# A change to a kernel

A Trainium2 kernel in raw Bass. Each change is traced through the code before it is run; then its result is given, and at the end why.

## The inputs

The reference program's inputs, by name, type and shape:

~~~text
x: float32 [8, 512, 32, 32]
L0_conv_Wq: float32 [512, 512]
L0_conv_bq: float32 [512]
L0_conv_Wk: float32 [512, 512]
L0_conv_bk: float32 [512]
L0_conv_Wv: float32 [512, 512]
L0_conv_bv: float32 [512]
L1_conv_weight: float32 [512, 512, 3, 3]
L1_conv_bias: float32 [512]
L1_conv_mask_weight: float32 [512]
L1_conv_filter: float32 [512, 1]
~~~

## The kernel

This version passes the check below. Parts that the changes do not touch are left out, as marked.

~~~python
# ... lines 1 to 4 stand in the diff
F16 = mybir.dt.float16
I32 = mybir.dt.int32
ALU = mybir.AluOpType
ACT = mybir.ActivationFunctionType
AX = mybir.AxisListType
P = 128
B, C, HW = 8, 512, 32
S = HW * HW
NC = C // P
HALF = 512
TOK = 128
D = 64
SEG = C // D
HPI = S // TOK
HPH = HALF // TOK
GRP = 16
WSCALE = 256.0
# ... lines 22 to 27 stand in the diff
UC = 192
UNIT_SLOTS = (1, 2, 4, 5)
UQ = B * len(UNIT_SLOTS)
PAIRS = B // 2
K8 = 2 * NC
PW = HW + 2
TJ = HW // 4
# ... lines 35 to 56 left out
def ring_items(u, nxt, prev, v_units, stat):
    first = sum(MAX_QUOTA[:u])
    tiles = [("max", first + k) for k in range(MAX_QUOTA[u])] if nxt else []
    at = {"a": tiles[0:1], "b": tiles[1:2], "c": tiles[2:]}
# ... lines 61 to 67 left out
    if prev == "direct":
        at["d"] = [x for x in at["d"] if x[0] != "den"]
    return at
# ... lines 71 to 80 stand in the diff
    x1 = nc.dram_tensor("x1_scratch", (B, C, S), F32, kind="Internal").ap()
    u_dram = nc.dram_tensor("u_scratch", (P, NPOS * 2, UQ * UC), F16, kind="Internal").ap()
# ... lines 83 to 88 left out
    with top:
        def sem(name):
            return top.enter_context(nc.semaphore(name))
        def sb(stack, name, shape, dt):
            return stack.enter_context(nc.sbuf_tensor(name, shape, dt))
        cst = sb(top, "cst", [P, C_END], F32)
# ... lines 95 to 101 left out
        rstd = sb(top, "rstd", [P, K8], F32)
        nbias = sb(top, "nbias", [P, K8], F32)
        mxy = sb(top, "mxy", [P, 4, K8], F32)
        mwf = sb(top, "mwf", [P, NC], F32)
# ... lines 106 to 116 left out
        s1 = {n: sem(n) for n in (
            "w_loaded0", "w_loaded1", "w_hi_done", "w_split", "x_loaded", "x_first0", "x_first1", "x_first2",
            "x_first3", "xr_loaded0", "xr_loaded1", "kb_clear", "xn_ready", "xn_hi", "xn_split",
            "qk_ready", "qk_out", "qk_full", "qk_split", "qk_moved", "ring_full", "ring_free",
            "min_done", "shift_sent", "shift_row", "scores_full", "exp_done", "pv_done", "sum0", "sum1",
            "u_in", "u_act", "u_pool",
            "u_out0", "u_out1", "u_out2", "den_full", "pv_out", "den_out", "den_in", "recip_done", "recip_out", "recip_in", "o_done", "resid_done", "x1_stored", "value_out")}
        def statistics(dve, signal, step, cols):
            def chain(ins):
                ins.then_inc(signal, 1)
                step.n += 1
            def sync():
                dve.wait_ge(signal, step.value())
# ... lines 130 to 167 left out
        _, STAT_AGG, STAT_DEV, STAT_STEPS = stat_steps(NC)
        S2_MOM, S2_AGG, S2_DEV, S2_STEPS = stat_steps(K8)
# ... lines 170 to 176 left out
        w_hi = sb(st1, "w_hi", [P, 3, NC, C], F16)
        w_lo = sb(st1, "w_lo", [P, 3, NC, C], F16)
        xn32 = sb(st1, "xn32", [P, HALF], F32)
        xn_hi = sb(st1, "xn_hi", [P, 2, NC, HALF], F16)
# ... lines 181 to 184 left out
        qk32 = sb(st1, "qk32", [P, 2, HALF], F32)
        val, xr, k_a, q_a, k_b, q_b = ([] for _ in range(6))
        for half in range(2):
# ... lines 188 to 191 left out
            own = [(val, "val", [P, HPH, C], F32), (xr, "xr", [P, NC, HALF], F32)] + [
# ... lines 193 to 205 left out
        stage = prob[:].rearrange("p (a k) n -> p a k n", a=2)
        PER_RING = HPI * (16 + 1 + 1) + 2 * HPH + 2
        def tokens(s):
            return s // HPH, slice((s % HPH) * TOK, (s % HPH + 1) * TOK)
        st1.close()
# ... lines 211 to 217 stand in the diff
        v_ring2 = [sb(st2, "v_0", [P, 2, VN], F16)]
        u_slab = [sb(st2, f"u_slab{n}", [P, 2, NC, C], F16) for n in range(3)]
        v_ring2.append(sb(st2, "v_1", [P, 2, VN], F16))
        v_ring2.append(sb(st2, "v_2", [P, 2, VN], F16))
        u_slab.append(sb(st2, "u_slab3", [P, 2, NC, C], F16))
        v_ring2.append(sb(st2, "v_3", [P, 2, VN], F16))
        m_sum = sb(st2, "m_sum", [P, 512], F32)
# ... lines 225 to 230 stand in the diff
        r_row, r_left = (r_mem[:, lo:lo + K8 * RK].rearrange("p (r w) -> p r w", w=TJ + 1) for lo in (0, TJ))
        r_blk = r_mem[:, 0:K8 * RK].rearrange("p (b n) -> p b n", n=BLK)
# ... lines 233 to 240 stand in the diff
        def v_rows(v):
# ... lines 242 to 248 stand in the diff
            return bank[4 * (pos % 2) + co]
        def free_sem(pos):
# ... lines 251 to 256 stand in the diff
            for c in range(NC):
                sp.dma_start(xr[0][:, c], x_img[0][:, c, 0:HALF]).then_inc(s1[f"x_first{c}"], 16)
                sp.dma_start(xs[:, c], x_img[0][:, c, HALF:S]).then_inc(s1[f"x_first{c}"], 16)
            sp.dma_start(cst[:], const).then_inc(s_const, 16)
# ... lines 261 to 269 left out
            def move_qk(which, t, half, first=False):
# ... lines 271 to 276 left out
                for e in range(2):
                    src = slice(e * D, (e + 1) * D)
# ... lines 279 to 307 left out
            def load_x(img, n):
                if n == 0:
                    sp.wait_ge(s1["xn_hi"], 8 * img)
                if n in (1, 2):
                    sp.wait_ge(s_stat, img * STAT_STEPS + NC * n)
                if n == 3:
                    sp.wait_ge(s1["xn_hi"], 8 * img + 4)
                half = n % 2
                sp.dma_start(xs[:], x_img[img][:, :, half * HALF:(half + 1) * HALF]).then_inc(s1["x_loaded"], 16)
# ... lines 317 to 327 stand in the diff
                if n >= NU:
# ... lines 329 to 333 left out
                sp.dma_start(u_slab[n % NU][:].rearrange("p l c n -> p l (c n)"),
                             u_dram[:, 2 * at:2 * at + 2, ky * NC * C:(ky + 1) * NC * C]).then_inc(s2[f"u_loaded{n % NU}"], 16)
            def slot(img, s, prev=True, nxt=True, more=True, ahead=True):
# ... lines 337 to 344 left out
                if s == 3 and more:
# ... lines 346 to 359 stand in the diff
                    move_qk(1, t + 1, 1 - s // HPH)
                if r == 1 and (s < HPH or more):
                    sp.wait_ge(s1["x1_stored"], 16 + 16 * t)
                    if s < HPH:
                        src = x_img[img][:, :, HALF:S]
                    else:
                        src = x_img[img + 1][:, :, 0:HALF]
                    sp.dma_start(xr[1 - s // HPH][:], src).then_inc(s1[f"xr_loaded{1 - s // HPH}"], 16)
                if prev:
# ... lines 369 to 387 stand in the diff
                    store_unit(unit, 0)
                if nxt:
# ... lines 390 to 395 stand in the diff
                    else:
                        store_x1(t - 1, img, 0)
            sp.sem_inc(s1["x1_stored"], 16)
            for n in range(3):
                sp.sem_inc(s1[f"u_out{n}"], 16)
            sp.wait_ge(s1["kb_clear"], 6)
# ... lines 402 to 439 left out
            for pair in range(PAIRS):
                for pos in range(NPOS):
                    for ky in range(3):
# ... lines 443 to 445 left out
                        at = (pos, ky)
# ... lines 447 to 461 left out
                        if pair == 0 and at == (0, 0) or 0 < pair + 1 < PAIRS - 1 and at == (5, 1):
                            nxt = 1 if at == (0, 0) else pair + 2
                            load_tile(nxt, 0)
                            load_tile(nxt, 1)
# ... lines 466 to 477 stand in the diff
                sp.wait_ge(s2[f"y_stored{b}"], 16 * (2 * PAIRS - 1))
                sp.wait_ge(s2[f"tile_stored{b}"], 16)
        @block.tensor
        def _(pe):
# ... lines 482 to 493 left out
            def first_pair_stat(k):
                dst = take()
                pe.wait_ge(s2["stat2_step"], (S2_AGG, S2_DEV)[k])
# ... lines 497 to 503 stand in the diff
                    if which + j > 0:
                        pe.wait_ge(s1["qk_out"], 4 * which + j)
                else:
                    pe.wait_ge(s1["qk_out"], 8 * t + 4 * which + j + 1)
# ... lines 508 to 513 stand in the diff
            def project_value(t, half, g):
                pe.wait_ge(s1["xn_split"], 2 + 4 * (t + 1))
# ... lines 516 to 571 left out
            def slot(img, s, prev=True, nxt=True, more=True):
# ... lines 573 to 575 left out
                proj = r < 3 and (s < HPH or more)
                for u in range(UNITS):
# ... lines 578 to 594 left out
                    if u == 0 and nxt and r == 3:
                        pe.wait_ge(s1["qk_moved"], 192 * (t + 2))
# ... lines 597 to 599 left out
                    if u == 0:
# ... lines 601 to 607 stand in the diff
                        weigh_pair(h - 1, (s - 1) % HPI, SEG // 2 - 1, den_direct(s - 1, more))
                    if u >= 2 and u % 2 == 0:
                        weigh_pair(h, s, u // 2 - 1, den_direct(s, more))
            pe.sem_inc(s1["pv_done"], 8)
# ... lines 612 to 619 left out
            for g in range(HPH):
                project_value(0, 0, g)
# ... lines 622 to 627 stand in the diff
                ring.loop(i)
# ... lines 629 to 687 left out
        def _(act):
# ... lines 689 to 705 left out
            def qk_evacuate(t, which, j, first=False):
                act.wait_ge(s1["qk_ready"], 8 * t + 4 * which + j + 1)
                act.wait_ge(s1["qk_split"], 8 * t + 4 * which + j + 1)
                col = (B_K, B_Q)[which] + j
                src = pv_bank if first and j % 2 else qk_bank
                act.activation(qk32[:, j % 2], src[:], ACT.Identity, bias=prm[:, col:col + 1],
                               scale=1.0 / WSCALE).then_inc(s1["qk_full"], 1)
                if j == 0 and not first:
                    act.wait_ge(s1["qk_moved"], 192 * t)
                act.activation(qk_hi[:, which, j], src[:], ACT.Identity, bias=prm[:, col:col + 1],
                               scale=1.0 / WSCALE).then_inc(s1["qk_out"], 1)
            def exp_tile(h, s, u, e, added=True):
# ... lines 718 to 721 left out
                act.activation(prob[:, (2 * u + e) % 8], sc_bank[bank_turn(s * 16 + 2 * u + e, 16 * HPI)[0]][:], ACT.Exp,
                               scale=float(D) ** -0.5).then_inc(s1["exp_done"], 1)
# ... lines 724 to 733 left out
            def unit_second(q):
                act.wait_ge(s1["u_out1"], 16 * q + 16)
                act.wait_ge(s1["u_pool"], 9 + 9 * q + 4)
                act.activation(u_w[1][:, :, 0], u_t[:], ACT.Copy).then_inc(s1["u_act"], 1)
                act.activation(u_g[:, 2], u_g[:, 2], ACT.Copy, scale=2.0).then_inc(s1["u_act"], 1)
                act.activation(u_g[:, 1], u_g[:, 1], ACT.Copy, scale=4.0).then_inc(s1["u_act"], 1)
            def unit_third(q):
                act.wait_ge(s1["u_out2"], 16 * q + 16)
                act.wait_ge(s1["u_pool"], 9 + 9 * q + 8)
# ... lines 743 to 756 stand in the diff
                if g >= NV:
                    act.wait_ge(s2["conv_full"], NC * (g - NV + 1))
                act.activation(v_ring2[g % NV][:, 0], v32[:], ACT.Copy).then_inc(s2["v_cast"], 1)
            def evacuate_first(pair, pos, co):
# ... lines 761 to 764 left out
                act.activation(y[:, co, pos], bank_at(pos, co)[:], ACT.Copy,
                               scale=(1.0 / 1024, -1.0 / 1536, 0.0, 1.0 / 6144)[pos]).then_inc(free_sem(pos), 1)
            def slot(img, s, prev=True, more=True):
# ... lines 768 to 770 left out
                for u in range(UNITS):
                    added = not den_direct(s - 1 + u // 4, more)
                    exp_tile(h, s, u, 0, added)
# ... lines 774 to 780 stand in the diff
                    if s in UNIT_SLOTS:
                        q = len(UNIT_SLOTS) * img + UNIT_SLOTS.index(s)
# ... lines 783 to 785 left out
                            unit_second(q)
# ... lines 787 to 811 stand in the diff
            for which in range(2):
                for j in range(NC):
# ... lines 814 to 819 stand in the diff
                    slot(i, s)
# ... lines 821 to 827 left out
            act.wait_ge(s1["x1_stored"], 16 + 16 * 2 * B)
            cast_v(2)
            for pair in range(PAIRS):
# ... lines 831 to 838 left out
                cast_v(g + 5)
# ... lines 840 to 846 stand in the diff
                if more:
                    for n in range(K8):
# ... lines 849 to 852 left out
        def _(pool):
# ... lines 854 to 877 left out
            def unit_second(q):
# ... lines 879 to 881 left out
                nc.gpsimd.tensor_tensor(u_g[:, 0], u_g[:, 0], u_g[:, 1], ALU.add).then_inc(s1["u_pool"], 1)
                pool.wait_ge(s1["u_pool"], 9 * q + 9 + 6)
                nc.gpsimd.tensor_tensor(u_t[:, 1], u_g[:, 0], u_g[:, 2], ALU.subtract).then_inc(s1["u_pool"], 1)
                nc.gpsimd.tensor_tensor(u_t[:, 0], u_g[:, 0], u_g[:, 2], ALU.add).then_inc(s1["u_pool"], 1)
            def unit_third(q):
                pool.wait_ge(s1["u_act"], 6 * q + 6)
                nc.gpsimd.tensor_tensor(u_w[2][:, :, 1], u_t[:], u_w[2][:, :, 0], ALU.subtract)\
                    .then_inc(s1["u_pool"], 1)
# ... lines 890 to 903 stand in the diff
                for u in range(UNITS):
                    if not more:
                        if s == 3 and u == 4:
                            pool.wait_ge(s1["qk_moved"], 192 * 2 * B)
                            pool.wait_ge(s1["value_out"], B * HPI)
# ... lines 909 to 918 stand in the diff
                        add_tile(h, s, u - 1)
                    if u == 6 and prev:
                        divide(h - 1)
                    if u == 7 and prev:
                        if s % HPH == 1:
                            pool.wait_ge(s1[f"xr_loaded{s // HPH}"], 16 * (img + 1))
                        residual(h - 1, (s - 1) % HPI)
                    if s in UNIT_SLOTS:
# ... lines 927 to 929 left out
                        if u == 5:
# ... lines 931 to 942 stand in the diff
            slot(0, 0, prev=False)
# ... lines 944 to 958 left out
        def _(dve):
            ring = Count(PER_RING)
            step = Count(STAT_STEPS)
            def item():
                dve.wait_ge(s1["ring_full"], ring.value() + 1)
                src = v_ring[bank_turn(ring.n, PER_RING)[0]]
# ... lines 965 to 976 left out
            def split_qk(t, which, j):
                n = 8 * t + 4 * which + j
                dve.wait_ge(s1["qk_full"], n + 1)
                dve.wait_ge(s1["qk_out"], 1 + n + 1)
                dve.tensor_tensor(qk_lo[:, which, j], qk32[:, j % 2], qk_hi[:, which, j], ALU.subtract)\
                    .then_inc(s1["qk_split"], 1)
# ... lines 983 to 988 left out
            def max_item(h, m):
                src = item()
# ... lines 991 to 997 left out
            def shift_item(h, s):
                src = item()
# ... lines 1000 to 1005 left out
            def value_item(h, half, g):
                src = item()
                dve.scalar_tensor_tensor(out=val[half][:, g], in0=src[:], scalar=1.0 / WSCALE, in1=bv_row[:],
                                         op0=ALU.mult, op1=ALU.add).then_inc(s1["value_out"], 1)
                dve.wait_ge(s1["value_out"], h + 1)
                dve.sem_inc(s1["ring_free"], 1)
            def den_item(h):
                src = item()
                dve.wait_ge(s1["resid_done"], h + 1)
                dve.tensor_copy(den_sb[:], src[:]).then_inc(s1["den_out"], 1)
# ... lines 1016 to 1022 stand in the diff
                dve.wait_ge(s1["den_in"], 32 * (h + 1))
                dve.wait_ge(s1["resid_done"], h + 1)
                dve.reciprocal(recip_col[:], den_col[:]).then_inc(s1["recip_done"], 1)
            def stat_item(img, k):
                src = item()
                (centre, finish)[k](src, s1["ring_free"])
            def first_pair_stat(k):
                src = item()
# ... lines 1031 to 1034 left out
            def chain(ins):
                ins.then_inc(s2["mask_step"], 1)
# ... lines 1037 to 1047 stand in the diff
            def table(lo, n):
# ... lines 1049 to 1067 stand in the diff
                sync()
                for a in range(2):
                    chain(dve.tensor_tensor(mxy[:, a], mxy[:, a], mxy[:, 3], ALU.mult))
                sync()
                chain(dve.tensor_scalar(mxy[:, 0:2], mxy[:, 0:2], 1.0, float(HW), ALU.max, ALU.min))
                sync()
                chain(dve.tensor_scalar(mxy[:, 0:2], mxy[:, 0:2], ROUND, ROUND, ALU.add, ALU.subtract))
                sync()
                chain(dve.tensor_scalar(mxy[:, 0:2], mxy[:, 0:2], 2.0 / (HW - 1), -1.0 - 2.0 / (HW - 1),
                                        ALU.mult, ALU.add))
                sync()
                chain(dve.tensor_tensor(wrow, table(C_ROWP, PW), over(mxy[:, 0], PW), ALU.subtract))
                chain(dve.tensor_tensor(wcol, table(C_COLP, 4 * (TJ + 1)), over(mxy[:, 1], 4 * (TJ + 1)),
                                        ALU.subtract))
                sync()
                for w in (wrow, wcol):
                    chain(dve.scalar_tensor_tensor(out=w, in0=w, scalar=-1.0, in1=w,
                                                   op0=ALU.mult, op1=ALU.max))
                sync()
                for w, n in ((wrow, PW), (wcol, 4 * (TJ + 1))):
                    w4 = w.rearrange("p (c i) w -> p c i w", i=2)
                    chain(dve.tensor_tensor(w4, w4, mwf[:].unsqueeze(2).unsqueeze(3).broadcast_to([P, NC, 2, n]),
                                            ALU.mult))
                sync()
                chain(dve.tensor_scalar(wrow, wrow, -1.0, 1.0, ALU.mult, ALU.add))
                sync()
# ... lines 1094 to 1100 stand in the diff
                ins.then_inc(s2["v_step"], 1)
# ... lines 1102 to 1104 left out
            def make_v(pair, pos):
                g = NPOS * pair + pos
                d = d_of
                if pos == 0:
                    dve.wait_ge(s2["relu_done"], K8 * (pair + 1))
# ... lines 1110 to 1126 left out
                elif pos in (1, 2):
                    ins = dve.tensor_tensor(v32[:], t_a[:], t_b[:], (ALU.add, ALU.subtract)[pos - 1])
# ... lines 1129 to 1131 left out
            def split_v(pair, pos):
                g = NPOS * pair + pos
                v = v_ring2[g % NV]
                dve.wait_ge(s2["v_cast"], g + 1)
                dve.wait_ge(s2["v_made"], g + 1)
                dve.tensor_tensor(v[:, 1], v32[:], v[:, 0], ALU.subtract).then_inc(s2["v_split"], 1)
# ... lines 1138 to 1171 left out
            def final(pair, co):
                own = tile2[co % 2] if pair == PAIRS - 1 and co >= 2 else res[co % 2]
# ... lines 1174 to 1176 left out
                dve.scalar_tensor_tensor(out=v, in0=y[:, co].rearrange("p k n -> p n k"),
                                         scalar=prm[:, B_CONV + co:B_CONV + co + 1], in1=v,
                                         op0=ALU.add, op1=ALU.add).then_inc(s2["final_done"], 1)
            def slot(img, s, prev=True, nxt=True, more=True, ahead=True):
                h = img * HPI + s
                t = img * 2 + s // HPH
                r = s % HPH
# ... lines 1184 to 1213 stand in the diff
                    items = ring_items(u, nxt, "direct" if den_direct(s - 1, more) else prev, proj and r == 2,
                                       stat_units(s, more))
                    for place in "abcd":
# ... lines 1217 to 1232 left out
                        for kind, a in items[place]:
# ... lines 1234 to 1242 left out
                            elif kind == "shift":
                                shift_item(h + 1, s + 1)
# ... lines 1245 to 1251 stand in the diff
                                split_qk(t + 1, 0, 3)
                            if u in (2, 4, 6):
                                split_qk(t + 1, 1, u // 2 - 1)
                        if r == 2 and u == 0:
# ... lines 1256 to 1263 stand in the diff
                moments(c, 1, xs[:, c])
            aggregate()
            dve.wait_ge(s_const, 48)
# ... lines 1267 to 1276 stand in the diff
                if n == 0:
# ... lines 1278 to 1283 left out
            for g in range(HPH):
                split_norm(0, 1, g, first=True)
# ... lines 1286 to 1291 stand in the diff
                ring.loop(i)
# ... lines 1293 to 1307 left out
            for pair in range(PAIRS):
                more = pair < PAIRS - 1
                if pair > 0:
# ... lines 1311 to 1313 left out
                            final(pair - 1, co)
# ... lines 1315 to 1331 stand in the diff
                if more:
                    group_sum(pair + 1, 0)
# ... lines 1334 to 1347 stand in the diff
                for co in range(NC):
# ... lines 1349 to 1398 left out
~~~

## The check

Each version is built for the chip and then run in the instruction-level simulator with its race detector on. The run must end, and the outputs must be finite and agree with the reference within bounds. A version can fail by a data race, a semaphore race, a deadlock, NaN or inf, wrong values, a read of memory that it has not written, or a refusal by the build. The simulator fills memory that was never written with NaN and refuses most reads of bytes that still belong to an earlier tile.

## Change 1, to the kernel above

~~~diff
--- before.py
+++ after.py
@@ -1,4 +1,5 @@
 from contextlib import ExitStack
+import numpy as np
 import concourse.bass as bass
 from concourse import mybir
 F32 = mybir.dt.float32
@@ -22,6 +23,7 @@
 EPS = 1e-5
 ROUND = 12582912.0
 MAGIC = float(0x5F3759DF)
+EIGHTS = float(np.array([8.0, 8.0], np.float16).view(np.float32)[0])
 UNITS = SEG
 MAX_QUOTA = [2, 3, 3, 3, 3, 2, 0, 0]
 C_ID, C_GRP, C_ONE, C_ROWI, C_ROWP, C_COLI, C_COLP, C_END = 0, 128, 256, 320, 354, 388, 424, 460
@@ -71,10 +73,19 @@
 def stat_units(s, more):
     if more:
         return (4, 6) if s == 1 else ()
-    return (3, 5) if s == 3 else ()
+    return (4, 6) if s == 3 else ()
+DIRECT = HPH + 1
 def den_direct(s, more):
-    return not more and s >= HPH
+    return not more and s >= HPI - DIRECT
 FIRST_ORDER = (0, 2, 1, 3)
+NORM_ORDER = (4, 5, 6, 7, 0, 1, 2, 3)
+TAIL_TILE = {(0, 1): (0, "mean 0"), (0, 3): (0, "mean 1"), (0, 5): (0, "rows"), (0, 6): (0, "cols 0"), (0, 7): (0, "cols 1"),
+             (1, 3): (2, "mean 0"), (1, 5): (2, "mean 1"), (1, 6): (2, "rows"), (1, 7): (2, "cols 0"), (2, 0): (2, "cols 1"),
+             (2, 2): (1, "mean 0"), (2, 4): (1, "mean 1"), (2, 5): (1, "rows"), (2, 6): (1, "cols 0"), (2, 7): (1, "cols 1"),
+             (3, 2): (3, "mean 0"), (3, 3): (3, "mean 1"), (4, 1): (3, "rows"), (4, 2): (3, "cols 0"), (4, 3): (3, "cols 1")}
+TAIL_NORM = ((4, 1), (4, 2), (4, 4), (4, 5), (5, 0), (5, 2), (5, 4), (5, 6))
+TAIL_MASK = ((5, 0), (5, 1), (5, 2), (5, 3), (5, 5), (5, 7), (6, 1), (6, 2))
+TAIL_RELU = ((5, 1), (5, 3), (5, 5), (5, 7), (6, 0), (6, 1), (6, 2), (6, 3))
 def build(nc, x, wqT, wkT, wvT, chan, bv, wcu, const, out):
     x_img = x.rearrange("b (c p) s -> b p c s", p=P)
     out_img = out.rearrange("b (c p) s -> b p c s", p=P)
@@ -211,7 +222,7 @@
         st2 = top.enter_context(ExitStack())
         tile2 = [sb(st2, f"tile2_{n}", [P, 2, S], F32) for n in range(2)]
         r_mem = sb(st2, "r_mem", [P, K8 * RK + TJ + 1], F32)
-        tab_mem = sb(st2, "tab_mem", [P, 4, K8, 4 * (TJ + 1)], F32)
+        tab_mem = sb(st2, "tab_mem", [P, 2, K8, 4 * (TJ + 1)], F32)
         t_a = sb(st2, "t_a", [P, VN], F32)
         t_b = sb(st2, "t_b", [P, VN], F32)
         v32 = sb(st2, "v32", [P, VN], F32)
@@ -225,6 +236,10 @@
         m_dif = sb(st2, "m_dif", [P, 512], F32)
         y = sb(st2, "y", [P, NC, 4, 512], F32)
         res = [sb(st2, f"res{n}", [P, 2, S], F32) for n in range(2)]
+        raw2 = sb(st2, "raw2", [P, 512], F32)
+        def raw_sums(pair, c):
+            own = raw2[:] if pair else qk32[:, 0] if c == 3 else xn32[:]
+            return (own[:, k * 4 * HW:(k + 1) * 4 * HW].rearrange("p (a i n) -> p a i n", a=2, i=2) for k in range(2))
         NV, NU = len(v_ring2), len(u_slab)
         r_k = r_mem[:, 0:K8 * RK].rearrange("p (q k h w) -> p k q h w", k=K8, q=4, h=PW)
         r_flat = r_mem[:, 0:K8 * RK].rearrange("p (q k n) -> p k q n", k=K8, q=4)
@@ -233,8 +248,7 @@
         QR = K8 * PW
         d_of = [r_left[:, 3 * QR - 1:4 * QR - 1, 0:TJ]] + [r_row[:, q * QR:(q + 1) * QR, 0:TJ] for q in range(4)] \
             + [r_row[:, 0:QR, 1:TJ + 1]]
-        rows, cols, wrow, wcol = (tab_mem[:, k] for k in range(4))
-        rows, wrow = rows[:, :, 0:PW], wrow[:, :, 0:PW]
+        wrow, wcol = tab_mem[:, 0, :, 0:PW], tab_mem[:, 1]
         mask_v = [v[:, 0:RK].rearrange("p (q n) -> p q n", q=4) for v in (t_a, t_b)]
         def v_view(v):
             return v.rearrange("p (k h w) -> p k h w", k=K8, h=PW)
@@ -242,7 +256,7 @@
             return v.rearrange("p (r w) -> p r w", w=TJ)
         s2 = {n: sem(n) for n in (
             "u_loaded0", "u_loaded1", "u_loaded2", "u_loaded3", "u_used", "tile_in0", "tile_in1", "stat2_step",
-            "sum2_full", "sum2_free", "pad_clear", "mask_step", "tables", "r_normed", "mask_out", "mask_used",
+            "tile_summed", "sum2_full", "sum2_free", "pad_clear", "mask_step", "tables", "r_normed", "mask_out", "mask_used",
             "relu_done", "v_step", "v_made", "v_cast", "v_split", "conv_full", "free0", "free1", "y_step",
             "final_done", "res_in0", "res_in1", "y_stored0", "y_stored1", "tile_stored0", "tile_stored1")}
         def bank_at(pos, co):
@@ -251,6 +265,8 @@
             return s2[f"free{pos % 2}"]
         def freed(pair, pos, co):
             return 12 * pair + 4 * (pos // 2) + co + 1
+        def words(v):
+            return v[:].rearrange("p u t -> p (u t)").bitcast(F32)
         block = top.enter_context(nc.Block())
         @block.sync
         def _(sp):
@@ -317,11 +333,12 @@
             def load_tile(pair, n):
                 if n < 2 and pair > 0:
                     sp.wait_ge(s2["r_normed"], K8 * (pair - 1) + 2 * (n + 3))
-                if 2 <= n < 6:
+                if n >= 2:
                     place = FIRST_ORDER.index(n - 2) if pair == 0 else n - 2
                     sp.wait_ge(s2["stat2_step"], S2_STEPS * pair + 4 * (place + 1))
-                if n >= 6:
-                    sp.wait_ge(s2["r_normed"], K8 * pair + 2 * (n - 5))
+                    sp.wait_ge(s2["tile_summed"], NC * pair + place + 1)
+                if n >= 4:
+                    sp.wait_ge(s2["r_normed"], K8 * pair + 2 * (n - 3))
                 sp.dma_start(tile2[n % 2][:], x1_pair[pair, n % 4]).then_inc(s2[f"tile_in{n % 2}"], 16)
             def load_slab(n):
                 at, ky = U_AT[n // 3 % NPOS], n % 3
@@ -346,14 +363,13 @@
                     load_x(img + 1, 3)
                 if s == 7 and more and ahead:
                     load_x(img + 2, 0)
-                if not more:
-                    if s == 2:
-                        sp.wait_ge(s1["qk_out"], 1 + 16 * B)
-                        load_tile(0, 1)
-                    if s == 3:
-                        load_tile(0, 4)
-                    if s == 4:
-                        load_tile(0, 6)
+                if s == 7 and more and not ahead:
+                    sp.wait_ge(s1["xn_hi"], 8 * B)
+                    sp.wait_ge(s1["x1_stored"], 16 + 16 * 4)
+                    load_tile(0, 0)
+                if s == 2 and not more:
+                    sp.wait_ge(s1["qk_out"], 1 + 16 * B)
+                    load_tile(0, 1)
                 if r == 1 and (s < HPH or more):
                     move_qk(0, t + 1, 1 - s // HPH)
                 if r == 2 and (s < HPH or more):
@@ -369,19 +385,9 @@
                     send_sums(img * HPI + s - 1)
                 if s == 0 and ahead:
                     load_x(img + 1, 1)
-                if s == 0 and not ahead:
-                    sp.wait_ge(s1["xn_hi"], 8 * B)
-                    sp.wait_ge(s1["x1_stored"], 16 + 16 * 4)
-                    load_tile(0, 0)
-                if not more:
-                    if s == 1:
-                        load_tile(0, 2)
-                    if s == 2:
-                        load_tile(0, 3)
-                    if s == 3:
-                        load_tile(0, 5)
-                    if s == 4:
-                        load_tile(0, 7)
+                if s == 4 and not more:
+                    load_tile(0, 4)
+                    load_tile(0, 5)
                 if s == 1 and more:
                     load_x(img + 1, 2)
                 if s in UNIT_SLOTS:
@@ -390,6 +396,8 @@
                     send_shift(img * HPI + s + 1, (s + 1) % HPI)
                 if s in UNIT_SLOTS:
                     store_unit(unit, 1)
+                if s == 0 and not ahead or s == 2 and not more:
+                    load_tile(0, 2 if s == 0 else 3)
                 if r == 0 and prev:
                     if s == 0:
                         store_x1(t - 1, img - 1, 1)
@@ -466,12 +474,9 @@
                         if pair < PAIRS - 1:
                             if at in ((0, 1), (0, 2)):
                                 load_tile(pair + 1, 1 + ky)
-                            if at == (1, 1):
+                            if at == (2, 2):
                                 load_tile(pair + 1, 4)
                                 load_tile(pair + 1, 5)
-                            if at == (2, 2):
-                                load_tile(pair + 1, 6)
-                                load_tile(pair + 1, 7)
             for co in range(NC):
                 store_out(PAIRS - 1, co)
             for b in range(2):
@@ -497,7 +502,8 @@
                 statistics_sum(pe, dst, k, K8).then_inc(s1["ring_full"], 1)
             def project_qk(t, half, which, j, first=False):
                 w = 1 - which
-                pe.wait_ge(s1["xn_split"], 2 + 4 * (t + 1))
+                if not first:
+                    pe.wait_ge(s1["xn_split"], 2 + 4 * (t + 1))
                 dst = qk_bank
                 if first:
                     dst = (qk_bank, pv_bank)[j % 2]
@@ -508,6 +514,8 @@
                 steps = [(a, b, c) for c in range(NC) for a, b in
                          ((w_hi, xn_hi), (w_hi, xn_lo), (w_lo, xn_hi))]
                 for n, (a, b, c) in enumerate(steps):
+                    if first and n % 3 == 0:
+                        pe.wait_ge(s1["xn_split"], 2 + c + 1)
                     mm = pe.matmul(dst[:], a[:, w, c, j * P:(j + 1) * P], b[:, half, c],
                                    start=(n == 0), stop=(n == len(steps) - 1))
                 mm.then_inc(s1["qk_ready"], 1)
@@ -601,7 +609,7 @@
                         pe.wait_ge(s1["shift_row"], 16 * (h + 1))
                     scores(h, s, u, 1)
                     run("c")
-                    if proj and r < 2 and u % 2:
+                    if proj and r < 2 and u % 2 and (prev or s):
                         project_qk(t + 1, 1 - s // HPH, r, u // 2)
                     run("d")
                     if u == 0 and prev:
@@ -622,6 +630,8 @@
             pe.wait_ge(s1["qk_moved"], 192)
             for m in range(16):
                 max_tile(0, m)
+                if m % 4 == 1:
+                    project_qk(1, 1, 0, m // 4)
             shift_item(0)
             slot(0, 0, prev=False)
             with pe.Fori(0, B - 2) as i:
@@ -743,14 +753,14 @@
                 act.activation(u_w[2][:, :, 0], u_t[:], ACT.Copy).then_inc(s1["u_act"], 1)
             def norm_tile(pair, n):
                 c, i = n // 2, n % 2
-                act.wait_ge(s2[f"tile_in{c % 2}"], 16 * (4 * pair + 2 + c // 2 + 1))
+                act.wait_ge(s2[f"tile_in{c % 2}"], 16 * (3 * pair + (2 if c >= 2 else 3)))
                 act.activation(r_k[:, n, :, 1:HW + 1, 0:TJ].rearrange("p q h w -> p h w q"),
                                tile2[c % 2][:, i].rearrange("p (h w q) -> p h w q", h=HW, q=4),
                                ACT.Identity, bias=nbias[:, n:n + 1], scale=rstd[:, n:n + 1])\
                     .then_inc(s2["r_normed"], 1)
             def relu(pair, n):
                 act.wait_ge(s2["mask_used"], K8 * pair + n + 1)
-                v = r_flat[:, n]
+                v = r_flat[:, NORM_ORDER[n]]
                 act.activation(v, v, ACT.Relu).then_inc(s2["relu_done"], 1)
             def cast_v(g):
                 act.wait_ge(s2["v_made"], g + 1)
@@ -774,7 +784,7 @@
                     exp_tile(h, s, u, 1, added)
                     if u == 0 and prev:
                         evacuate_pv(h - 1)
-                    if r < 2 and u % 2 and (s < HPH or more):
+                    if r < 2 and u % 2 and (s < HPH or more) and (prev or s):
                         qk_evacuate(t + 1, r, u // 2)
                     if s in (2, 6) and more and u % 2:
                         normed(img + 1, s // HPH, u // 2)
@@ -787,25 +797,28 @@
                         if u == 6:
                             unit_third(q)
                     if not more:
-                        if s == 3 and u >= 6 or s == 4 and u in (0, 1, 3, 4, 6, 7):
-                            if s == 3 and u == 6:
-                                act.wait_ge(s2["stat2_step"], S2_STEPS)
-                                act.wait_ge(s2["pad_clear"], 3)
-                            norm_tile(0, u - 6 if s == 3 else (2, 3, 0, 4, 5, 0, 6, 7)[u])
-                        if s == 5 and u == 7:
-                            relu(0, 0)
-                        if s == 6 and u < 7:
-                            relu(0, u + 1)
-                        if s == 6 and u == 7:
+                        if (s, u) == TAIL_NORM[0]:
+                            act.wait_ge(s2["stat2_step"], S2_STEPS)
+                            act.wait_ge(s2["pad_clear"], 3)
+                        if (s, u) in TAIL_NORM:
+                            norm_tile(0, NORM_ORDER[TAIL_NORM.index((s, u))])
+                        if (s, u) in TAIL_RELU:
+                            relu(0, TAIL_RELU.index((s, u)))
+                        if s == 6 and u == 6:
                             act.wait_ge(s1["x1_stored"], 16 + 16 * (2 * B - 1))
                             cast_v(0)
-                        if s == 7 and u == 3:
+                        if s == 7 and u == 2:
                             for n in range(3):
                                 act.wait_ge(s1[f"u_out{n}"], 16 + 16 * UQ)
                             cast_v(1)
             act.sem_inc(s1["exp_done"], 4)
             act.sem_inc(s1["qk_out"], 1)
             act.sem_inc(s1["pv_out"], 1)
+            act.wait_ge(s1["kb_clear"], 4)
+            act.activation(mwf[D:P], q_b[0][D:P, 0, 0:NC], ACT.Identity)
+            act.wait_ge(s1["w_loaded0"], 16)
+            act.activation(w_hi[:, 1].rearrange("p c n -> p (c n)"), stage[:, 0].rearrange("p c n -> p (c n)"),
+                           ACT.Copy, scale=WSCALE).then_inc(s1["w_hi_done"], 1)
             act.wait_ge(s_const, 48)
             for c in range(NC):
                 normed(0, 0, c, first=True)
@@ -814,6 +827,8 @@
                     qk_evacuate(0, which, j, first=True)
             for c in range(NC):
                 normed(0, 1, c, first=True)
+            for j in range(NC):
+                qk_evacuate(1, 0, j)
             slot(0, 0, prev=False)
             with act.Fori(0, B - 2) as i:
                 for s in range(1, HPI):
@@ -840,7 +855,7 @@
                 if more:
                     act.wait_ge(s2["stat2_step"], S2_STEPS * (pair + 2))
                     act.wait_ge(s2["v_made"], g + 6)
-                    for n in range(K8):
+                    for n in NORM_ORDER:
                         norm_tile(pair + 1, n)
                 for co in range(NC):
                     evacuate_first(pair, 3, co)
@@ -890,14 +905,17 @@
             def mask_tile(pair, n):
                 if n == 0:
                     pool.wait_ge(s2["tables"], pair + 1)
-                    if pair > 0:
+                    if pair == 0:
+                        pool.wait_ge(s1["pv_out"], 1 + B * HPI - HPH)
+                    else:
                         pool.wait_ge(s2["v_made"], NPOS * pair)
                 if n >= 2:
                     pool.wait_ge(s2["mask_used"], K8 * pair + n - 1)
                 wide = [P, 4, PW, TJ + 1]
+                k = NORM_ORDER[n]
                 nc.gpsimd.tensor_tensor(
-                    mask_v[n % 2].rearrange("p q (h w) -> p q h w", h=PW), wrow[:, n].unsqueeze(1).unsqueeze(3).broadcast_to(wide),
-                    wcol[:, n].rearrange("p (q w) -> p q w", q=4).unsqueeze(2).broadcast_to(wide), ALU.subtract)\
+                    mask_v[n % 2].rearrange("p q (h w) -> p q h w", h=PW), wrow[:, k].unsqueeze(1).unsqueeze(3).broadcast_to(wide),
+                    wcol[:, k].rearrange("p (q w) -> p q w", q=4).unsqueeze(2).broadcast_to(wide), ALU.subtract)\
                     .then_inc(s2["mask_out"], 1)
             def slot(img, s, prev=True, more=True):
                 h = img * HPI + s
@@ -909,10 +927,12 @@
                             nc.gpsimd.memset(r_row[:, :, TJ:TJ + 1], 0.0).then_inc(s2["pad_clear"], 1)
                             nc.gpsimd.memset(r_blk[:, :, 0:TJ], 0.0).then_inc(s2["pad_clear"], 1)
                             nc.gpsimd.memset(r_blk[:, :, BLK - TJ - 1:BLK - 1], 0.0).then_inc(s2["pad_clear"], 1)
-                        if s == 5 and u >= 5:
-                            mask_tile(0, u - 5)
-                        if s == 6 and u < 5:
-                            mask_tile(0, u + 3)
+                        if s == 4 and u >= 6:
+                            mask_tile(0, u - 6)
+                        if s == 5 and u in (2, 3, 4, 6):
+                            mask_tile(0, (2, 3, 4, 6).index(u) + 2)
+                        if s == 6 and u in (0, 1):
+                            mask_tile(0, u + 6)
                     if u == 0 and prev and not den_direct(s - 1, more):
                         add_tile(h - 1, (s - 1) % HPI, SEG - 1)
                     if u >= 2 and not den_direct(s, more):
@@ -931,12 +951,11 @@
                             unit_second(q)
                         if u == 7:
                             unit_third(q)
-            for half in range(2):
-                nc.gpsimd.memset(k_b[half][D:P], 0.0).then_inc(s1["kb_clear"], 1)
-                nc.gpsimd.memset(q_b[half][D:P], 0.0).then_inc(s1["kb_clear"], 1)
+            for v in (k_b[0], q_b[0]):
+                nc.gpsimd.memset(words(v)[D:P], 0.0).then_inc(s1["kb_clear"], 1)
             pool.wait_ge(s1["kb_clear"], 4)
             for half in range(2):
-                nc.gpsimd.memset(k_b[half][D:D + 1], 8.0).then_inc(s1["kb_clear"], 1)
+                nc.gpsimd.memset(words(k_b[half])[D:D + 1], EIGHTS).then_inc(s1["kb_clear"], 1)
             pool.sem_inc(s1["sum1"], 7)
             pool.sem_inc(s1["u_pool"], 9)
             pool.sem_inc(s1["resid_done"], 1)
@@ -1016,7 +1035,7 @@
                 dve.wait_ge(s1["den_out"], h + 1)
                 dve.sem_inc(s1["ring_free"], 1)
             def den_from_bank(h):
-                dve.wait_ge(s1["den_full"], h - (B * HPI - HPH) + 1)
+                dve.wait_ge(s1["den_full"], h - (B * HPI - DIRECT) + 1)
                 dve.wait_ge(s1["resid_done"], h + 1)
                 dve.tensor_copy(den_sb[:], qk_bank[:]).then_inc(s1["den_out"], 1)
             def invert_sums(h):
@@ -1037,11 +1056,31 @@
                 mstep.n += 1
             def sync():
                 dve.wait_ge(s2["mask_step"], mstep.n)
-            def tile_moments(pair, c):
-                dve.wait_ge(s2[f"tile_in{c % 2}"], 16 * (4 * pair + c // 2 + 1))
+            def tile_moments(pair, c, i):
+                dve.wait_ge(s2[f"tile_in{c % 2}"], 16 * (3 * pair + c // 2 + 1))
+                for half in range(2):
+                    moments2(2 * c + i, half, tile2[c % 2][:, i, half * HALF:(half + 1) * HALF])
+            def row_sums(pair, c):
+                raw, _ = raw_sums(pair, c)
+                chain(dve.tensor_reduce(raw[:, 0], tile2[c % 2][:].rearrange("p i (h w) -> p i h w", w=HW), AX.X, ALU.add))
+            def column_sums(pair, c, i):
+                raw, _ = raw_sums(pair, c)
+                chain(dve.tensor_reduce(raw[:, 1, i], tile2[c % 2][:, i].rearrange("p (h w) -> p w h", w=HW), AX.X, ALU.add))
+            def weigh_sums(pair, c):
+                raw, raw_w = raw_sums(pair, c)
+                sync()
+                dve.sem_inc(s2["tile_summed"], 1)
+                own = slice(2 * c, 2 * c + 2)
+                chain(dve.tensor_tensor(raw_w, raw, cst[:, C_ROWI + 1:C_ROWI + 1 + HW].unsqueeze(1).unsqueeze(1)
+                                        .broadcast_to([P, 2, 2, HW]), ALU.mult))
+                chain(dve.tensor_reduce(mxy[:, 2, own], raw[:, 0], AX.X, ALU.add))
+                sync()
+                chain(dve.tensor_reduce(mxy[:, 0:2, own], raw_w, AX.X, ALU.add))
+            def tile_sums(pair, c):
+                row_sums(pair, c)
                 for i in range(2):
-                    for half in range(2):
-                        moments2(2 * c + i, half, tile2[c % 2][:, i, half * HALF:(half + 1) * HALF])
+                    column_sums(pair, c, i)
+                weigh_sums(pair, c)
             def group_sum(pair, k):
                 dve.wait_ge(s2["sum2_full"], 2 * (pair - 1) + k + 1)
                 (centre2, finish2)[k](bank_at(k, NC - 1), s2["sum2_free"])
@@ -1049,19 +1088,16 @@
                 return cst[:, lo:lo + n].unsqueeze(1).broadcast_to([P, K8, n])
             def over(v, n):
                 return v.unsqueeze(2).broadcast_to([P, K8, n])
-            def sums(pair, n):
-                dve.wait_ge(s2["r_normed"], K8 * pair + n + 1)
-                chain(dve.tensor_reduce(rows[:, n], r_k[:, n].rearrange("p q h w -> p h q w"), AX.XY, ALU.add))
-                chain(dve.tensor_reduce(cols[:, n].rearrange("p (q w) -> p q w", q=4),
-                                        r_k[:, n].rearrange("p q h w -> p q w h"), AX.X, ALU.add))
-            def make_tables():
-                sync()
-                chain(dve.tensor_tensor(wrow, rows, table(C_ROWI, PW), ALU.mult))
-                chain(dve.tensor_tensor(wcol, cols, table(C_COLI, 4 * (TJ + 1)), ALU.mult))
-                chain(dve.tensor_reduce(mxy[:, 2], rows, AX.X, ALU.add))
-                sync()
-                chain(dve.tensor_reduce(mxy[:, 0], wrow, AX.X, ALU.add))
-                chain(dve.tensor_reduce(mxy[:, 1], wcol, AX.X, ALU.add))
+            def make_tables(pair):
+                if pair == 0:
+                    dve.wait_ge(s1["qk_moved"], 192 * 2 * B)
+                sync()
+                chain(dve.tensor_tensor(mxy[:, 0:3], mxy[:, 0:3], rstd[:].unsqueeze(1).broadcast_to([P, 3, K8]), ALU.mult))
+                sync()
+                for a, n in ((0, HW * (HW + 1) // 2 * HW), (1, HW * (HW + 1) // 2 * HW), (2, S)):
+                    chain(dve.scalar_tensor_tensor(out=mxy[:, a], in0=nbias[:], scalar=float(n), in1=mxy[:, a],
+                                                   op0=ALU.mult, op1=ALU.add))
+                sync()
                 chain(dve.tensor_scalar(mxy[:, 2], mxy[:, 2], 1e-9, None, ALU.max))
                 sync()
                 chain(dve.reciprocal(mxy[:, 3], mxy[:, 2]))
@@ -1094,7 +1130,8 @@
                 dve.sem_inc(s2["tables"], 1)
             def mask_tile(pair, n):
                 dve.wait_ge(s2["mask_out"], K8 * pair + n + 1)
-                v = r_flat[:, n]
+                dve.wait_ge(s2["r_normed"], K8 * pair + n + 1)
+                v = r_flat[:, NORM_ORDER[n]]
                 dve.scalar_tensor_tensor(out=v, in0=mask_v[n % 2], scalar=-1.0, in1=v,
                                          op0=ALU.max, op1=ALU.mult).then_inc(s2["mask_used"], 1)
             def v_chain(ins):
@@ -1184,30 +1221,24 @@
                 proj = r < 3 and (s < HPH or more)
                 for u in range(UNITS):
                     if not more:
-                        if (s, u) in ((1, 1), (2, 1), (2, 5), (3, 1)):
-                            tile_moments(0, FIRST_ORDER[((1, 1), (2, 1), (2, 5), (3, 1)).index((s, u))])
-                        if s == 3 and u == 2:
+                        if s == 3 and u == 4:
                             aggregate2()
-                        if s == 4 and u == 7:
+                        if s == 4 and u == 4:
                             chain(dve.tensor_scalar(mwf[:], prm[:, B_FILT:B_FILT + NC], 1.0, None, ALU.is_equal))
                             sync()
                             chain(dve.tensor_tensor(mwf[:], mwf[:], prm[:, B_MASKW:B_MASKW + NC], ALU.mult))
-                        if s == 4 and u in (1, 2, 4, 5, 7) or s == 5 and u < 3:
-                            sums(0, (0, 0, 1, 0, 2, 3, 0, 4)[u] if s == 4 else u + 5)
-                        if s == 5 and u == 4:
-                            make_tables()
-                        if s == 5 and u >= 6:
-                            mask_tile(0, u - 6)
-                        if s == 6 and u < 6:
-                            mask_tile(0, u + 2)
-                        if s == 6 and u == 7:
+                        if s == 4 and u == 5:
+                            make_tables(0)
+                        if (s, u) in TAIL_MASK:
+                            mask_tile(0, TAIL_MASK.index((s, u)))
+                        if s == 6 and u == 5:
                             dve.wait_ge(s1["x1_stored"], 16 + 16 * (2 * B - 1))
                             make_v(0, 0)
+                        if s == 6 and u == 7:
+                            split_v(0, 0)
                         if s == 7 and u == 1:
-                            split_v(0, 0)
-                        if s == 7 and u == 3:
                             make_v(0, 1)
-                        if s == 7 and u == 6:
+                        if s == 7 and u == 4:
                             split_v(0, 1)
                     if s == 1 and u == 3 and more:
                         aggregate()
@@ -1245,7 +1276,7 @@
                             else:
                                 den_item(h - 1)
                     if s < HPH or more:
-                        if r == 0 and u in (2, 4, 6):
+                        if r == 0 and u in (2, 4, 6) and (prev or s):
                             split_qk(t + 1, 0, u // 2 - 1)
                         if r == 1:
                             if u == 0:
@@ -1256,8 +1287,20 @@
                             split_qk(t + 1, 1, 3)
                     if u == 4 and prev:
                         invert_sums(h - 1)
+                    if (not more or s == 0 and not ahead) and (s, u) in TAIL_TILE:
+                        c, part = TAIL_TILE[s, u]
+                        if part == "rows":
+                            row_sums(0, c)
+                        elif part.startswith("cols"):
+                            column_sums(0, c, int(part[-1]))
+                            if part == "cols 1":
+                                weigh_sums(0, c)
+                        else:
+                            tile_moments(0, c, int(part[-1]))
             for name, credit in (("ring_free", 2), ("sum0", 7), ("o_done", 1), ("qk_split", 2), ("xn_split", 2)):
                 dve.sem_inc(s1[name], credit)
+            for v in (k_b[1], q_b[1]):
+                dve.memset(words(v)[D:P], 0.0).then_inc(s1["kb_clear"], 1)
             for c in range(NC):
                 dve.wait_ge(s1[f"x_first{c}"], 32)
                 moments(c, 0, xr[0][:, c])
@@ -1267,10 +1310,12 @@
             stat_item(0, 0)
             stat_item(0, 1)
             for n, k in enumerate((1, 0, 2)):
-                dve.wait_ge(s1[f"w_loaded{n % 2}"], 16 * (n // 2 + 1))
+                if n:
+                    dve.wait_ge(s1[f"w_loaded{n % 2}"], 16 * (n // 2 + 1))
                 hi, lo = (t_[:, k].rearrange("p c n -> p (c n)") for t_ in (w_hi, w_lo))
                 src = stage[:, n % 2].rearrange("p c n -> p (c n)")
-                dve.tensor_scalar(hi, src, WSCALE, None, ALU.mult).then_inc(s1["w_hi_done"], 1)
+                if n:
+                    dve.tensor_scalar(hi, src, WSCALE, None, ALU.mult).then_inc(s1["w_hi_done"], 1)
                 dve.wait_ge(s1["w_hi_done"], n + 1)
                 dve.scalar_tensor_tensor(out=lo, in0=src, scalar=WSCALE, in1=hi,
                                          op0=ALU.mult, op1=ALU.subtract).then_inc(s1["w_split"], 1)
@@ -1286,6 +1331,8 @@
                 value_item(g, 0, g)
             for m in range(16):
                 max_item(0, m)
+                if m in (6, 10, 14):
+                    split_qk(1, 0, m // 4 - 1)
             shift_item(0, 0)
             slot(0, 0, prev=False)
             with dve.Fori(0, B - 2) as i:
@@ -1315,17 +1362,22 @@
                     split_v(pair, 2)
                 make_v(pair, 3)
                 if more:
-                    tile_moments(pair + 1, 0)
+                    for i in range(2):
+                        tile_moments(pair + 1, 0, i)
                 split_v(pair, 3)
                 if more:
-                    tile_moments(pair + 1, 1)
+                    tile_sums(pair + 1, 0)
+                    for i in range(2):
+                        tile_moments(pair + 1, 1, i)
+                    tile_sums(pair + 1, 1)
                 if pair > 0:
                     final(pair - 1, 2)
                     final(pair - 1, 3)
                 make_v(pair, 4)
                 if more:
-                    tile_moments(pair + 1, 2)
-                    tile_moments(pair + 1, 3)
+                    for c in (2, 3):
+                        for i in range(2):
+                            tile_moments(pair + 1, c, i)
                     aggregate2()
                 split_v(pair, 4)
                 make_v(pair, 5)
@@ -1334,14 +1386,12 @@
                     group_sum(pair + 1, 1)
                 split_v(pair, 5)
                 if more:
-                    for n in range(4):
-                        sums(pair + 1, n)
+                    tile_sums(pair + 1, 2)
+                    tile_sums(pair + 1, 3)
                 for co in range(NC):
                     evacuate(pair, 2, co)
                 if more:
-                    for n in range(4, K8):
-                        sums(pair + 1, n)
-                    make_tables()
+                    make_tables(pair + 1)
                     for n in range(K8):
                         mask_tile(pair + 1, n)
                     make_v(pair + 1, 0)
~~~

### Trace

1. Hunks in order.
 - Constants: `EIGHTS`, `stat_units` (4, 6), `DIRECT` = 5, `NORM_ORDER`, and the `TAIL_*` schedules.
 - Buffers: `tab_mem` drops from 4 planes to 2. `raw2` is new. `raw_sums` places pair 0's raw sums in `xn32`, or in `qk32[:, 0]` for c == 3.
 - Semaphore `tile_summed`, and `words()`.
 - SP: `load_tile` goes from 8 to 6 loads a pair, at new places.
 - PE: the first projection waits per channel tile; `project_qk(1, 1, 0, j)` moves into the max loop.
 - ACT: the `mwf` dummy, `w_hi[:, 1]`, norm and relu order, early `qk_evacuate(1, 0, j)`.
 - Pool: memsets through `words`, and mask order.
 - DVE: tile sums taken from raw x1, `make_tables(pair)`, two memsets, `split_qk(1, 0, j)` in the max loop.

2. `kb_clear`. Pool clears `k_b[0]`, `q_b[0]`; DVE clears `k_b[1]`, `q_b[1]`. That makes 4, and Pool's `wait_ge(s1["kb_clear"], 4)` precedes its two EIGHTS writes, giving the 6 SP waits for. ACT's wait for 4 needs all four clears, since the last two cannot come earlier. The bits of `EIGHTS` are two fp16 8.0 values, finite as fp32. `mwf[D:P]` takes zeros and is rewritten whole by DVE at (4, 4).

3. `w_hi_done`. ACT gives 1 from k = 1 and `stage[:, 0]`. DVE at n = 0 waits for 1, at n = 1 writes and waits for 2, at n = 2 writes and waits for 3. DVE's own increments follow its wait for ACT's, so no count can be met by the wrong one.

4. First projection: `xn_split` 2 + c + 1 runs 3, 4, 5, 6; the old wait was 6. Channel tiles are split in order under credit 2, so each matmul group's operands are covered.

5. Does the early half-1 query/key work deadlock? `project_qk(1, 1, 0, j)` at m = 1, 5, 9, 13 waits `qk_out` 9 + j, one of which is credit. `qk_evacuate(1, 0, 2)` needs `qk_split` 11, so 9 real splits, the ninth being DVE's at m = 6. `(1, 0, 3)` needs the split at m = 10. DVE's m = 6 item needs earlier ring tiles and the projections that PE issues ahead of it (m = 1 and 5), none of which needs that split. Split j = 3 stays at slot 1, u = 0. In slot 0 the `(prev or s)` guard removes the same four calls from PE, ACT and DVE. No cycle appears.

6. Tile loads. Buffer 0 takes loads 0, 2, 4 and buffer 1 takes 1, 3, 5. `16 * (3 * pair + c // 2 + 1)` is 16, 32 for the sums; norm waits 32 for c 2, 3 and 48 for c 0, 1. Load 4 waits `r_normed` 2, after norms 4 and 5 of tile 2; load 5 waits 4, after tile 3. For pair > 0, loads 0 and 1 wait 6 and 8 of the earlier pair. All agree with `NORM_ORDER`. Pair 0 order 0, 2, 1, 3 gives `tile_summed` 1, 2, 3, 4 through `FIRST_ORDER.index`.

7. SP order in the tail: load 3 at the end of slot 2 waits `tile_summed` 3, which DVE raises at (2, 7). Earlier in that slot SP has issued what DVE needs from it, `load_tile(0, 1)` and `send_sums` among it, so DVE can get there. Loads 4 and 5 in slot 4 wait for ACT at (4, 2) and (4, 5), whose gate is `S2_STEPS` from DVE (3, 4). These close.

8. Where do pair 0's raw sums lie? `xn32` belongs to `st1`, which is closed before `tile2` and `r_mem` are allocated over it. Lines 170 to 176 are left out, but the waits indicate 8 KiB of `xs` first: for the old bytes `tile2_0` waits only `xn_hi` (its `x1_stored` wait is for the data it loads), while `tile2_1` waits for `qk_out`. On that layout `w_hi` is 8–20 KiB, `w_lo` 20–32, `xn32` 32–34. `tile2` takes 0–16 and `r_mem` starts at 16. With 4·34·9 words for each of K8 = 8, it holds about 9800 words and ends near 54.3 KiB. That fits Pool's guards: `value_out` for `w_hi[:, 2]`, `qk_moved` for `qk_hi`. So `xn32` is inside `r_mem`, starting at its word 4096.

9. Do the pad clears touch the raw sums? `r_row[:, :, TJ:TJ + 1]` writes every word congruent to 8 modulo 9. Word 4103 = 9·455 + 8 is word 7 of `xn32`. Raw and weighted sums occupy words 0 to 255, so about 28 pad words fall in them.

10. When does each side run? Tile 1 uses `xn32` from (2, 5) to (2, 7): "rows", "cols 0", "cols 1", then `weigh_sums`, which reads `raw` and writes and reads `raw_w`. Pool's memsets run at slot 3, u = 4, after only
 `pool.wait_ge(s1["qk_moved"], 192 * 2 * B)` and `pool.wait_ge(s1["value_out"], B * HPI)`.

11. Does either wait cover (2, 7)? The last query/key split is at slot 2, u = 0, so `qk_moved` says nothing of u = 7. Value items are ring items of slot 2, and the tile work is at the bottom of each unit, after them. Even a last value item in u = 7 precedes `column_sums` and `weigh_sums`.

12. Could another Pool wait cover it? `divide(h - 1)` in slot 2 at u = 6 depends at most on `invert_sums` at DVE u = 4. Slot 3's divide is at u = 6, after the memsets. Slot 3 is now direct (3 >= 8 - 5), so Pool has only `add_tile(h - 1, ..., SEG - 1)` at u = 0, of a slot 2 exponential. Its body is left out; ACT's exponential does not depend on DVE's (2, 7) work on any printed line. SP's wait on `tile_summed` 3 comes after the moves Pool waits for, and that increment itself precedes the weighting reads. Nothing printed orders the two.

13. Tile 3 uses `qk32[:, 0]` instead, which by this layout lies past `r_mem` near `t_a` and `t_b`. Pool's mask write there waits `tables`, raised after `make_tables`. That one closes; `xn32` for tile 1 has no such guard. The Trainium skill's overview says engines run in parallel and synchronize only through semaphores, so program position in slots 2 and 3 orders nothing.

14. Remaining: `make_tables(0)` waits `qk_moved` before its tables. `mask_tile` on DVE now waits for `r_normed` too, in the same order. The closed-form sums use n(n+1)/2·HW with HW = 32 and S, consistent with weighting by index plus one.

15. Weighing: counts and arithmetic hold where visible. The fault expected first is Pool's pad memsets over `xn32` while DVE may still be using tile 1's raw sums, a cross-engine race with no printed order. The remaining doubt is the omitted allocation lines and `add_tile`.

Verdict before the run: it fails with a data race (chance of passing: 30 in 100).

### Result

The version failed with a data race.

~~~text
RaceCondition: Single-core race (core 0)
WRITE(xn32) without proper synchronization with prior op WRITE(r_mem) which is Pool instruction #809, but this WRITE is only synchronized with Pool instructions through #796.
Prior Instruction I-13612 :  PL Memset wait:S[value_out]>=64 out=[dt.float32@r_mem_set+8:[[9801, 128], [9, 1088]]] mode=Const constant=0  update:S[pad_clear]++1
Current Instruction I-16378 : DVE TensorReduce out=[dt.float32@xn32_set+96:[[512, 128], [1, 32]]] in=[dt.float32@tile2_1_set+1024:[[2048, 128], [1, 32], [32, 32]]] op=AluOpType.add axis=AxisListType.X  update:S[mask_step]++1
Prior Instruction Traceback:
  File 
~~~

## Trying a fix

Steps 9 to 12 found it. Pool's memset of 1088 words at step 9 from `r_mem` word 8 meets DVE's reduce into `xn32` words 96 to 127: `column_sums(0, 1, 1)` at (2, 7). The memsets need a wait for tile 1's last weighing.

~~~diff
--- before.py
+++ after.py
@@ -925,4 +925,5 @@
                             pool.wait_ge(s1["qk_moved"], 192 * 2 * B)
                             pool.wait_ge(s1["value_out"], B * HPI)
+                            pool.wait_ge(s2["mask_step"], 6 * (NC - 1))
                             nc.gpsimd.memset(r_row[:, :, TJ:TJ + 1], 0.0).then_inc(s2["pad_clear"], 1)
                             nc.gpsimd.memset(r_blk[:, :, 0:TJ], 0.0).then_inc(s2["pad_clear"], 1)
~~~

Each tile chains one row sum, two column sums and three weighing operations, so tiles 0, 2 and 1 bring `mask_step` to 18, before all three memsets. DVE's slot 2 work appears to need nothing from Pool after that point, so no cycle is expected. Tile 3 uses `qk32` instead. The risks are an omitted `mask_step` increment and a later race in the reordered tail that this one hid. Chance of passing: 76 in 100.

The patched version passed the check.

The run confirms the cure in the simulator: the race is gone and no later fault shows. The patched version was not run on a chip. The wait orders the three clears, and with them Pool's later work, after tile 1's last weighing. The run does not prove the omitted lines free of `mask_step` increments, though the passing check fits the count of 18. No other printed place needs the same wait.

## Why change 1 failed

The deciding rule is in the Trainium skill's overview: engines run in parallel and synchronize only through semaphores. Before the change the same clears needed no such wait, because the sums were reduced from `r_k` into `tab_mem` and nothing used `xn32` as scratch this late. On a chip the clears could zero words of the raw sums and give wrong mask parameters (not run).

The trace in hindsight. The forecast was right, and for the reported cause. Steps 9 to 12 decided it.

One detail of step 5 is false: the `(prev or s)` guard removes four calls each from PE and ACT but only three from DVE (u = 2, 4, 6), since the split of j = 3 stays at slot 1; the verdict does not rest on it. Step 7 is imprecise too: DVE's `aggregate2` at (3, 4) does not complete `S2_STEPS`. The two `first_pair_stat` items follow it, and `stat_units` now places their units at 4 and 6 of slot 3. ACT's first norm at (4, 1) still comes later in the schedule, so the verdict does not rest on this either. Recounted: with `xn32` at word 4096 of `r_mem`, 28 of the step-9 words fall in its words 0 to 255.

Step 8's base address rested on omitted allocation lines. Step 12 rested on the omitted bodies of `add_tile` and `divide`. The message settles both doubts as far as needed: the buffers overlap, and nothing orders the pair. The guard of step 13 on `qk32` stands unchanged in the patched version.

To carry over. When a change places scratch data in a closed stack's old buffer, find which new tensor covers those bytes and check that each early write to those bytes, such as a pad clear on another engine, is ordered after the scratch's last read or write, by its own wait or through a chain of waits.
